# A change to a kernel

A Trainium2 kernel in raw Bass. Each change is traced through the code before it is run; then its result is given, and at the end why.

## The inputs

The reference program's inputs, by name, type and shape:

~~~text
x: float32 [6250, 256]
src: int32 [100000]
dst: int32 [100000]
edge_weight: float32 [100000]
L0_mix_W_qk: float32 [2, 256, 256]
L0_mix_b_qk: float32 [2, 256]
L0_mix_W_v: float32 [256, 256]
L0_mix_b_v: float32 [256]
L0_mix_gamma: float32 [256]
L0_mix_beta: float32 [256]
L0_ffn_gamma: float32 [256]
L0_ffn_beta: float32 [256]
L0_ffn_Wr: float32 [256, 8]
L0_ffn_br: float32 [8]
L0_ffn_W1: float32 [8, 256, 512]
L0_ffn_b1: float32 [8, 512]
L0_ffn_W2: float32 [8, 512, 256]
L0_ffn_b2: float32 [8, 256]
~~~

## The kernel

This version passes the check below. Parts that the changes do not touch are left out, as marked.

~~~python
from contextlib import ExitStack
import concourse.bass as bass
from concourse import mybir
F32 = mybir.dt.float32
BF16 = mybir.dt.bfloat16
I32 = mybir.dt.int32
U32 = mybir.dt.uint32
ALU = mybir.AluOpType
ACT = mybir.ActivationFunctionType
AX_X = mybir.AxisListType.X
P = 128
PI = 3.141592653589793
# ... lines 13 to 16 left out
def gnn_layer(nc, x, src, dst, edge_weight, W_qk, b_qk, W_v, b_v, bn_gamma, bn_beta,
# ... lines 18 to 43 left out
    HC = 9
    RC = 33
    NCH = HC + RC
    RB = 11
    PH = HL // BK
    CK = 3
    NGR, HG = NCH // CK, HC // CK
    HK, RK = 16, 10
    HS = HG * HK
    STEPS = HS + (NGR - HG) * RK
# ... lines 54 to 72 left out
    with ctx:
# ... lines 74 to 122 left out
        hrec = prep(HL, HREC, parts=HP)
        ends_f, ends_hi = [prep(PB + PH, parts=EP) for _ in range(2)]
        ends_hi16, ends_lo = [prep(PB + PH, dt=BF16, parts=EP) for _ in range(2)]
        col16 = R1[0:EP, NT * D:NT * D + P // 2].bitcast(BF16)
        slots, counted, upsum = [prep(NCH) for _ in range(3)]
        block_of = prep(NCH, dt=U32)
        h_arrays = [prep(HL, parts=HP) for _ in range(6)]
        w1s = R3[:, 0:NX * KB * H].rearrange("p (e k h) -> p e k h", e=NX, k=KB)
        w2s = R3[:, NX * KB * H:].rearrange("p (e k d) -> p e k d", e=NX, k=H // P)
        early_rows = Carve(R1)
        ends = early_rows(NB)
        junk = early_rows(G, NB, dt=BF16)
        rows = early_rows(G, BL)
        chunk = Carve(R1)
        turned_rows = chunk(KB, G * P)
        assert chunk.at <= early_rows.at
        chunk.at = early_rows.at
        recs = chunk(G, REC)
        fld = chunk(24, G)
        ahead_fld = chunk(6, G)
        Ot = chunk(G, D, dt=BF16)
        pos = chunk(2, G)
        cur = chunk(6, G)
        idx = chunk(2, G, dt=U32)
        tb16 = chunk(G, dt=BF16)
        last16 = chunk(G, dt=BF16)
        keep = chunk(G, KB)
        assert chunk.at <= 3 * 4 * D
        slotmask = chunk(P)
        hits = chunk(2 * G, P)
        seenat = chunk(2 * G, P, dt=BF16)
        othpart = chunk(G, P)
        LmI = chunk(G, P)
        Yt = chunk(G, P)
        Wc = chunk(G, P)
        Jt = chunk(G, P)
        chunk.at += (4 - G) * 14 * P
        at_both = chunk.at
        Both = chunk(G, D)
        chunk.at = at_both + 4 * D
        Bmat = chunk(G, D)
        Rt = chunk(G, D, dt=BF16)
        STm = chunk(G, D)
        GT = chunk(G, KB * P)
        Vs = chunk(D)
        ident2 = chunk(P)
        col0b = chunk(D, dt=BF16)
        found_at = Carve(R1)
        found_at.at = 3 * 4 * D
        events_r = found_at(RC, BK * REC)
        events_h = found_at(HC, BK * HREC)
        assert found_at.at <= 6 * 4 * D
        at_pick = found_at.at
        past_r, mask_r, picked_r = found_at(RB, BK + 1), found_at(RB, BK), found_at(RB, REC, BK)
        assert found_at.at <= at_both
        found_at.at = at_pick
        past_h, mask_h, picked_h = found_at(HC, BK + 1), found_at(HC, BK), found_at(HC, HREC, BK)
        assert found_at.at <= at_both
        found_at.at = at_pick
        gam_T, pair_T = found_at(P, parts=NCH), found_at(P, parts=NCH)
        gam_row = found_at(NCH + 1, parts=1)
        carried = found_at(2, parts=NCH)
        found_at.at = at_both
        words_h, words_r = found_at(HC, HREC), found_at(RC, REC)
        ab_of = found_at(2, NCH)
        a_of, b_of = ab_of[:, 0, :], ab_of[:, 1, :]
        w_lo, w_hi, t_of, t_at, not_t, rank, is_pair, second, valid, ahead_by, span, same, both_in, factor_of, cos_of, sin_of, sign_of, less_of = [found_at(NCH) for _ in range(18)]
        assert found_at.at <= at_both + 4 * D
        soft = Carve(R4)
        xng = [soft(4, D) for _ in range(3)]
        wk, wv, Pacc, wq, wqT, bn = [soft(KB, D) for _ in range(6)]
        bvB = soft(D)
        addrow = Pacc.rearrange("p k d -> p (k d)")[:, 0:DC]
        addhi = Pacc.rearrange("p k d -> p (k d)")[:, DC:DC + DC // 2].bitcast(BF16)
        turned0 = soft(KB, D)
        swapper = turned0[:, 1, P:D]
        for free in (wqT, bn, turned0):
            flat_free = free.rearrange("p k d -> p (k d)")
            h_arrays += [flat_free[0:HP, HL * i:HL * (i + 1)] for i in range(4 if free is turned0 else 6)]
        (hi_raw, hj_raw, h_theta, h_i, h_j, h_turn, h_part, h_lo, h_hi, h_same, h_pair, h_one, h_tag, h_cont, h_last, h_incl,
         h_sign, h_sin, h_cos, h_ss, h_a, h_b) = h_arrays
        h_less, h_prod, h_rest, h_last_row = h_turn, h_part, h_i, h_j
        tabled = Carve(R4)
        RING, RING_G = 6, 2
        onehot = tabled(RING, D, dt=BF16)
        placed = tabled(RING_G * CK, 2 + WIDE * HK, dt=BF16)
        ranked = tabled(RING_G, CK * HK, dt=BF16)
        matched = tabled(2, CK * (CK + 1) // 2 * P, dt=BF16)
        before = tabled(CK * P)
        parts = tabled(NCH, WIDE, dt=BF16)
        rows16 = tabled(NCH, dt=BF16)
        col1b = tabled(D, dt=BF16)
        rest_of = tabled(2, NCH)
        assert tabled.at <= 11 * D
        table = Carve(R4)
        AB = table(2, KB, STEPS)
        Tc, Tm, Tb = [table(KB, STEPS) for _ in range(3)]
        hist3 = table(KB, 3, STEPS + 1)
        cells = table(KB, NGR)
        over = table(KB, NGR)
        flat_Tm, flat_Tb = Tm.rearrange("p k s -> p (k s)"), Tb.rearrange("p k s -> p (k s)")
        eqk = flat_Tm[:, 0:2 * HS].rearrange("p (g k) -> p g k", g=2)
        got = flat_Tb[:, 0:4 * HS].rearrange("p (g w k) -> p g w k", g=2, w=2)
        assert table.at <= 11 * D
        late = Carve(R4)
        xt = [late(4, D) for _ in range(2)]
        squares = late(4, D)
        PT, lam = [squares[:, 2 * i:2 * i + 2, :] for i in range(2)]
        Lleft = squares[:, 3, 0:G * P // 2].rearrange("p (g n) -> p g n", g=G)
        moe = Carve(R2)
        b2B = moe(NX, D)
        w1c = [moe(KB, H) for _ in range(2)]
        xm = [moe(DM) for _ in range(2)]
        xmT = [moe(D) for _ in range(2)]
        hT = [moe(H // P, P) for _ in range(2)]
        yb = [moe(D) for _ in range(2)]
        rebuilt = [moe(D) for _ in range(2)]
        firsts = [moe(D) for _ in range(2)]
        b2t = [moe(D) for _ in range(2)]
        blend = [moe(D) for _ in range(2)]
        ident = sb("ident", [P, P])
        identb = sb("identb", [P, P], BF16)
        tri = sb("tri", [P, P])
        trib = sb("trib", [P, P], BF16)
        ones = sb("ones", [P, P])
        onesb = sb("onesb", [P, P], BF16)
        col0 = sb("col0", [P, D])
        col1 = sb("col1", [P, P])
        prow = sb("prow", [P, 1])
        prow1 = sb("prow1", [P, 1])
        allow = sb("allow", [P, 1])
        slotnum = sb("slotnum", [P, G])
        sought = sb("sought", [P, G])
        odd = sb("odd", [P, 1])
        even = sb("even", [P, 1])
        turned_sign = sb("turned_sign", [P, 1])
        below = sb("below", [P, 1])
        prow2 = sb("prow2", [P, 1])
        rawpos = sb("rawpos", [P, G])
        always = sb("always", [P, G])
        slotkey = sb("slotkey", [P, G])
        sums4 = sb("sums4", [P, 4])
        sums3 = sb("sums3", [P, 3])
        beyond = sb("beyond", [P, 1])
        c255 = sb("c255", [EP, 1])
        total2 = sb("total2", [P, 1])
        padrec = sb("padrec", [P, 2 * REC])
        bad = sb("bad", [P, 9])
        neutral = sb("neutral", [P, 12])
        ab = sb("ab", [P, G, 2])
        abo = sb("abo", [P, G, 2])
        mixab = sb("mixab", [P, 4, G])
        flush = sb("flush", [P, 2, KB])
        calm = sb("calm", [P, 2, KB])
        seen = sb("seen", [P, 2, G])
        found = sb("found", [P, G])
        Mrot = sb("Mrot", [P, KB, D])
        comb = sb("comb", [P, KB, DC])
        small = sb("small", [P, 16])
        unread = sb("unread", [P, 8])
        bq_c = sb("bq_c", [P, KB])
        bk_c = sb("bk_c", [P, KB])
        bng_c = sb("bng_c", [P, KB])
        bnb_c = sb("bnb_c", [P, KB])
        gam_c = sb("gam_c", [P, KB])
        bet_c = sb("bet_c", [P, KB])
        wr_s = sb("wr_s", [P, KB, NX])
# ... lines 290 to 407 left out
        assert cells_of(2 * HG - 1)[1] + 2 + WIDE * RK <= 512 and cells_of(NGR - 1)[1] + 2 + WIDE * RK <= 512
        SPANS = ((0, HG, 0), (HG, 2 * HG, HS), (2 * HG, NGR, HS + HG * RK))
# ... lines 410 to 415 left out
        def by_vector(c):
            return c % 4 == 3
# ... lines 418 to 848 left out
        def _(act):
# ... lines 850 to 981 left out
            def onehot_rows(c, m):
                if c == 0:
                    act.wait_ge(S["edge_dve"], PLACED)
                    act.wait_ge(S["mix_psum"], NG12 + 1)
                if c >= RING:
                    act.wait_ge(S["T_psum"], c - RING + 1)
                nc.scalar.activation(onehot[:, c % RING, :], col0[:, :], ACT.Abs, bias=not_t[:, c:c + 1]).then_inc(S["abs_own"], 1)
                act.wait_ge(S["abs_own"], m)
                nc.scalar.activation(onehot[:, c % RING, :], onehot[:, c % RING, :], ACT.Relu, bias=1.0, scale=-1.0).then_inc(S["onehot_ok"], 1)
            for c in range(NCH):
                if not by_vector(c):
                    onehot_rows(c, c + 1 - c // 4)
# ... lines 994 to 1124 left out
        def _(dve):
# ... lines 1126 to 1495 left out
            def onehot_rows(c):
                if c >= RING:
                    dve.wait_ge(S["T_psum"], c - RING + 1)
                TS(onehot[:, c % RING, :], col1b, t_of[:, c:c + 1], None, ALU.is_equal).then_inc(S["onehot_dve"], 1)
            def mark_ranks(g):
                K = ranks_of(g)
                dve.wait_ge(S["rank_own"], CK * (g + 1))
                TT(ranked[:, g % RING_G, 0:CK * K].rearrange("p (c k) -> p c k", c=CK), over_tiles(col0[:, 0:K], CK),
                   rank[:, CK * g:CK * (g + 1)].rearrange("p (c a) -> p c a", a=1).broadcast_to([P, CK, K]), ALU.is_equal).then_inc(S["ranked_own"], 1)
            def place_events(g):
                K, at = ranks_of(g), g % RING_G * CK
                dve.wait_ge(S["ranked_own"], g + 1)
                if g >= RING_G:
                    dve.wait_ge(S["T_psum"], CK * (g - RING_G + 1))
                TT(placed[:, at:at + CK, 2:2 + WIDE * K].rearrange("p c (w k) -> p c w k", w=WIDE),
                   ranked[:, g % RING_G, 0:CK * K].rearrange("p (c a k) -> p c a k", c=CK, a=1).broadcast_to([P, CK, WIDE, K]),
                   parts[:, CK * g:CK * (g + 1), :].rearrange("p c (w a) -> p c w a", a=1).broadcast_to([P, CK, WIDE, K]), ALU.mult).then_inc(S["placed_ok"], 1)
            def build_composites():
                tl = el
                dve.wait_ge(S["T_psum"], NCH)
                for span in SPANS:
                    g0, g1, s0 = span
                    K, view = ranks_of(g0), cells_view(span)
                    nc.vector.tensor_copy(cells[:, :, g0:g1], view[:, :, :, 0])
                    for w in range(2):
                        last = nc.vector.tensor_reduce(AB[:, w, :, s0:s0 + (g1 - g0) * K].rearrange("p b (g k) -> p b g k", k=K),
                                                       view[:, :, :, 2 + 3 * K * w:2 + 3 * K * (w + 1)].rearrange("p b g (t k) -> p b g k t", t=3), AX_X, ALU.add)
                tl(last)
                A, Bv = AB[:, 0], AB[:, 1]
                TS(over[:, :, 0:HG], cells[:, :, 0:HG], HK + 0.5, None, ALU.is_gt)
                tl(TS(over[:, :, HG:NGR], cells[:, :, HG:NGR], RK + 0.5, None, ALU.is_gt))
                nc.vector.tensor_reduce(bad[:, 5:6], over.rearrange("p b g -> p (b g)"), AX_X, ALU.add).then_inc(S["pair_dve"], 1)
                nc.vector.memset(hist3[:, :, 0, 0], 1.0)
                nc.vector.memset(hist3[:, :, 1, 0], 0.0)
                for g0, g1, s0, s1, K in ((0, HG, 0, HS, HK), (HG, NGR, HS, STEPS, RK)):
                    n = g1 - g0
                    TT(Tm[:, :, s0:s1].rearrange("p b (g k) -> p b g k", k=K),
                       col0[:, 0:K].rearrange("p (b g k) -> p b g k", b=1, g=1).broadcast_to([P, KB, n, K]),
                       cells[:, :, g0:g1].rearrange("p b (g k) -> p b g k", k=1).broadcast_to([P, KB, n, K]), ALU.is_ge)
                TS(Tc, A, 3.0, None, ALU.is_ge)
                tl(STT(Tb, A, 3.0, A, ALU.is_lt, ALU.mult))
                tl(TT(Tm, Tm, Tb, ALU.add))
                TT(hist3[:, :, 2, 0:HS], Tc[:, :, 0:HS], Bv[:, :, 0:HS], ALU.mult)
                tl(STT(Tb, A, 3.0, Bv, ALU.is_lt, ALU.mult))
                for kb in range(KB):
                    nc.vector.tensor_tensor_scan(hist3[:, kb, 0, 1:STEPS + 1], Tm[:, kb, :], Tc[:, kb, :], 1.0, ALU.mult, ALU.add)
                    last = nc.vector.tensor_tensor_scan(hist3[:, kb, 1, 1:STEPS + 1], Tm[:, kb, :], Tb[:, kb, :], 0.0, ALU.mult, ALU.add)
                last.then_inc(S["pair_dve"], 1)
                dve.wait_ge(S["edge_pe"], OVERS)
                tl(nc.vector.tensor_reduce(bad[:, 7:8], bank[6][:, 0:KB], AX_X, ALU.add))
                tl(TT(bad[:, 7:8], bad[:, 7:8], bad[:, 0:1], ALU.add))
                tl(TS(bad[:, 8:9], bad[:, 7:8], 0.5, None, ALU.is_gt))
                TS(n_groups_i[:, :], bad[0:1, 8:9], float(RAWS), 1.0, ALU.mult, ALU.add).then_inc(S["ngroups"], 1)
                for h, gs in enumerate(HALVES):
                    m, at = len(gs), slice(gs[0], gs[-1] + 1)
                    dve.wait_ge(S["edge_pe"], (U_A, U_B)[h])
                    u = bank[2 + h][:, 0:3 * HS * m].rearrange("p (g w k) -> p g w k", g=m, w=3)
                    tl(TT(eqk[:, 0:m], u[:, :, 2, :], slotkey[:, at].rearrange("p (g a) -> p g a", a=1).broadcast_to([P, m, HS]), ALU.is_equal))
                    tl(TT(got[:, 0:m], u[:, :, 0:2, :], eqk[:, 0:m].rearrange("p g (a k) -> p g a k", a=1).broadcast_to([P, m, 2, HS]), ALU.mult))
                    tl(nc.vector.tensor_reduce(ab[:, at, :], got[:, 0:m], AX_X, ALU.add))
                dve.sem_inc(S["pair_dve"], 1)
                TT(mixab[:, 0, :], cs, ab[:, :, 1], ALU.mult)
                tl(TT(cs, cs, ab[:, :, 0], ALU.mult))
                dve.wait_ge(S["edge_pe"], SWAPPED)
                abo = bank[5][:, 0:2 * G].rearrange("p (g w) -> p g w", w=2)
                TT(mixab[:, 1, :], co, abo[:, :, 1], ALU.mult)
                tl(TT(co, co, abo[:, :, 0], ALU.mult))
                tl(TT(cz, mixab[:, 0, :], mixab[:, 1, :], ALU.add))
                slow = bad[:, 8:9].bitcast(U32)
                tl(nc.vector.copy_predicated(fld[:, 2:5, :].rearrange("p a g -> p (a g)"), slow.broadcast_to([P, 3 * G]), neutral[:, 0:3 * G]))
                nc.vector.tensor_copy(flush[:, 0, :], hist3[:, :, 0, STEPS])
                tl(nc.vector.tensor_copy(flush[:, 1, :], hist3[:, :, 1, STEPS]))
                tl(nc.vector.copy_predicated(flush[:, :, :].rearrange("p a k -> p (a k)"), slow.broadcast_to([P, 2 * KB]), calm[:, :, :].rearrange("p a k -> p (a k)")))
                dve.sem_inc(S["pair_dve"], 1)
            mix_step(NG12 - 2)
            for kb in range(KB):
                last = nc.vector.tensor_copy(Mrot[:, kb, kb * P:(kb + 1) * P], ident[:, :])
            last.then_inc(S["M_ready"], 1)
            dve.wait_ge(S["xn_ready"], NG12 + 1)
            pick_head()
            mix_step(NG12 - 1)
            event_rows()
            mix_step(NG12)
            weighted_sum(NG12)
            nc.vector.tensor_copy(rows16, t_of)
            nc.vector.memset(placed[:, :, 0:2], 1.0)
            nc.vector.memset(before[:, 0:(CK - 1) * P], 1.0)
            TS(before[:, (CK - 1) * P:CK * P], col0[:, 0:P], prow[:, :], None, ALU.is_lt)
            el(TS(col1b, col0[:, :], 1.0, None, ALU.add))
            event_factors()
            rank_rows(0)
            scan_factors()
            rank_rows(1)
            scan_chunks()
            rank_rows(2)
            rescale()
# ... lines 1592 to 1598 stand in the diff
                    if g < NGR:
# ... lines 1600 to 1609 stand in the diff
                    find_hits(0, range(G))
                    find_latest(0)
                    mark_latest(0)
                    for kb in range(KB):
                        last = TS(turned_rows[:, kb, :], spread_into(0)[:, 0:G * P], (prow1, prow2)[kb][:, :], None, ALU.is_equal)
                    last.then_inc(S["pair_dve"], 1)
            build_composites()
            own_reads(0)
            other_part(0)
            build_L(0)
            dve.wait_ge(S["M_ready"], 1)
            dve.wait_ge(S["mix_acc"], NG12 + 1)
            dve.sem_inc(S["M_done"], 1)
            dve.wait_ge(S["empty_group"], 1)
            first_guess(0)
            find_last(0)
            n = dve.value_load(n_groups_i[0:1, 0:1], min_val=1, max_val=4 * NE)
            with loop(dve, 0, n) as k:
                k1 = k + 1
                factor(k, 0)
                swap(k)
                take_fields(k1)
                targets_rows(k)
                other_rows(k)
                find_hits(k1, (0, 1))
                factor(k, 1)
                apply_m(k, 0)
                find_hits(k1, HALVES[1])
                factor(k, 2)
                find_latest(k1)
                apply_m(k, 1)
                factor(k, 3)
                mark_latest(k1)
                apply_m(k, 2)
                factor(k, 4)
                own_reads(k1)
                other_part(k1)
                build_L(k1)
                factor(k, 5)
                rows_read(k)
                find_last(k1)
                kept(k)
                first_guess(k1)
            link = own
            dve.wait_ge(S["wload"], 16 * 10)
            for kb in range(KB):
                last = TS(wrg[:, kb, :], wr_s[:, kb, :], gam_c[:, kb:kb + 1], None, ALU.mult)
            last.then_inc(S["wrg_ok"], 1)
            link(nc.vector.reciprocal(rsum[:, :], ssum[:, :]))
            dve.wait_ge(S["mix_acc"], NG12 + 1)
            for kb in range(KB):
                last = TS(Pacc[:, kb, :], Pacc[:, kb, :], rsum[:, kb:kb + 1], None, ALU.mult)
            link(last)
            dve.sem_inc(S["pn_ok"], 1)
            pl = own
            pl(nc.vector.memset(comb[:, :, AVG:DC], 0.0))
            pl(nc.vector.memset(addparts[:, :], 0.0))
            dve.wait_ge(S["pe"], 2)
            link(nc.vector.tensor_copy(PT, bank[0].rearrange("p (a b) -> p a b", a=KB)))
            dve.sem_inc(S["pT_ok"], 1)
            apply_m(n, 0)
            link(nc.vector.tensor_copy(wqT, bank[1].rearrange("p (a b) -> p a b", a=KB)))
            pl(nc.vector.memset(addrow[:, D + NX:DC], 0.0))
            dve.wait_ge(S["pe"], 3)
            for kb in range(KB):
                last = TT(lam[:, kb, :], bank[2][:, kb * D:(kb + 1) * D], bvB[:, :], ALU.add)
            link(last)
            for kb in range(KB):
                last = nc.vector.bn_stats(lamstats[:, kb, :], lam[:, kb, :])
            link(last)
            for kb in range(KB):
                last = nc.vector.bn_aggr(mvl[:, kb, :], lamstats[:, kb, :])
            link(last)
            link(nc.vector.tensor_copy(small[:, 6:8], mvl[:, :, 1]))
            dve.sem_inc(S["lamstats_ok"], 1)
            apply_m(n, 1)
            dve.wait_ge(S["act"], 7)
            link(nc.vector.reciprocal(small[:, 8:10], small[:, 4:6]))
            link(TT(small[:, 8:10], small[:, 8:10], bng_c[:, :], ALU.mult))
            for kb in range(KB):
# ... lines 1690 to 1902 left out
        def _(pe):
# ... lines 1904 to 2082 left out
            def put_events(c):
# ... lines 2084 to 2087 left out
                pe.wait_ge(S["onehot_dve"] if by_vector(c) else S["onehot_ok"], (c + 1) // 4 if by_vector(c) else c + 1 - c // 4)
                for kb in range(KB):
                    last = mm(bank[2 * half + kb][:, at:at + w], onehot[:, c % RING, kb * P:(kb + 1) * P], placed[:, c % (RING_G * CK), 0:w],
# ... lines 2091 to 2098 left out
            for g in range(NGR):
# ... lines 2100 to 2103 left out
                if g + 2 < NGR:
# ... lines 2105 to 2307 left out
~~~

## The check

Each version is built for the chip and then run in the instruction-level simulator with its race detector on. The run must end, and the outputs must be finite and agree with the reference within bounds. A version can fail by a data race, a semaphore race, a deadlock, NaN or inf, wrong values, a read of memory that it has not written, or a refusal by the build. The simulator fills memory that was never written with NaN and refuses most reads of bytes that still belong to an earlier tile.

## Change 1, to the kernel above

~~~diff
--- before.py
+++ after.py
@@ -1592,7 +1592,6 @@
             onehot_rows(3)
             scaled_back()
             part_events()
-            mark_ranks(0)
             for g in range(1, NGR + 1):
                 for i in range(CK):
                     c = CK * g + i
@@ -1600,10 +1599,8 @@
                         rank_rows(c)
                         if by_vector(c + 2) and c + 2 < NCH:
                             onehot_rows(c + 2)
-                    if i == 0:
-                        place_events(g - 1)
-                if g < NGR:
-                    mark_ranks(g)
+                    if i < 2:
+                        (mark_ranks, place_events)[i](g - 1)
                 if g == 8:
                     el(STT(slotmask, col0[:, 0:P], below[:, :], col1[:, :], ALU.is_lt, ALU.mult))
                     take_fields(0)
~~~

### Trace

1. Hunks in order.
 - Hunk 1 drops `mark_ranks(0)` ahead of the group loop: `ranked[:, 0]`, a wait on `rank_own`, an increment of `ranked_own`.
 - Hunk 2 drops `place_events(g - 1)` at `i == 0` and `mark_ranks(g)` at the end of the trip. It adds `mark_ranks(g - 1)` at `i == 0` and `place_events(g - 1)` at `i == 1`. Touched: `ranked`, `placed`, and the semaphores `rank_own`, `ranked_own`, `placed_ok`, `T_psum`. Shapes and index formulas inside the helpers do not change.

2. Constants: HC = 9, RC = 33, so NCH = 42. CK = 3 gives NGR = 14. RING = 6 and RING_G = 2. `by_vector(c)` holds for c = 3, 7, 11, 15, and so on.

3. Is every group still marked and placed once? g runs from 1 to 14, so `g - 1` runs from 0 to 13 for both helpers. At g = 14 the rank and one-hot work is skipped by `if g < NGR:`, while the tuple line stays outside that guard and still runs `mark_ranks(13)` and `place_events(13)`. The totals of `ranked_own` and `placed_ok` stay at 14 each.

4. Does `mark_ranks(g - 1)` find its ranks? It waits `rank_own >= CK * g`. At g = 1 that is 3, and `rank_rows(0)`, `(1)`, `(2)` are issued earlier. At g = 4 it is 12, from chunks 0 to 11. The body of `rank_rows` is left out; the name and the unchanged count suggest one increment per chunk. The extra `rank_rows(3g)` issued first only raises a `>=` wait's count.

5. Is `ranked` reused too early? `mark_ranks(g)` writes slot g % 2, last read by `place_events(g - 2)`. In the new order `place_events(g - 2)` comes one whole trip earlier on the same vector queue, and before `mark_ranks(g)` the queue waits in `place_events(g - 1)` for `ranked_own >= g`, the increment of `mark_ranks(g - 1)`, which is issued after that read. `place_events(g)` then waits `ranked_own >= g + 1`, which covers its own read. The slot distance is no shorter than before.

6. Can `place_events` itself wait too long? For group 3 it waits `T_psum >= CK * (3 - 2 + 1)` = 6, which is groups 0 and 1. Those are placed by then, so its own wait is satisfiable.

7. The neighbour that now precedes it is `onehot_rows(c + 2)`. It waits `T_psum >= c' - RING + 1` with c' = c + 2, which means chunks 0 to c' - 6 have been put. With c = 3g + i, the last chunk needed is 3g + i - 4.
 - i = 0 needs chunk 3g - 4, in group g - 2, placed in the previous trip.
 - i = 1 needs chunk 3g - 3, the first of group g - 1.
 - i = 2 needs chunk 3g - 2, also in group g - 1.
 The question is whether group g - 1 is placed before the i = 1 wait. It used to be, at i = 0; now `place_events(g - 1)` is issued after the i = 1 one-hot call.

8. First trips by hand.
 - g = 1: c + 2 = 5, 6, 7. Chunk 7 at i = 2 waits T_psum >= 2, inside group 0, placed at i = 1. It passes.
 - g = 2: c + 2 = 8, 9, 10; none belongs to the vector engine.
 - g = 3: c + 2 = 11 at i = 0 waits T_psum >= 6, groups 0 and 1, both placed. It passes.
 - g = 4: c + 2 = 14 at i = 0 is not a vector chunk, and `mark_ranks(3)` runs. At i = 1, c = 13 and c + 2 = 15, so `onehot_rows(15)` waits T_psum >= 10.

9. Can T_psum reach 10 there? `build_composites` waits T_psum for NCH = 42, and `place_events` counts CK per group, so the count is one per chunk. Ten means `put_events(9)` has finished. Its `mm` reads `placed[:, c % (RING_G * CK), 0:w]` at slot 3, which must hold group 3. Its wait on the placed rows lies among lines left out, but that product is written only by `place_events(3)`, whose `placed_ok` increment is the signal for it. So far groups 0, 1 and 2 are placed, chunks 0 to 8, and T_psum stops at 9.

10. `place_events(3)` sits behind `onehot_rows(15)` on the same vector queue. The vector engine waits for the tensor engine's chunk 9, and the tensor engine waits for group 3 from the vector engine. Nothing else in the printed code raises T_psum. The same pattern would recur at g = 8 and g = 12 (c + 2 = 27 and 39).

11. Weighing: the marking move holds up, and slot reuse stays ordered. The placing move closes a cycle at g = 4 that does not depend on timing. The forecast is a deadlock, with one unseen link being the tensor engine's wait on `placed_ok`; without it chunk 9 would read group 1's stale rows.

Verdict before the run: it deadlocks (chance of passing: 3 in 100).

### Result

The version deadlocked.

~~~text
DeadlockException: Deadlock detected!
simulate(): machine quiescent with 18 timeline(s) still parked — deadlock:
  core 0 I-131: parked on SemWait { wait: SyncWait { sync_type: semaphore, id: 167, ant_name: Some("s_ngroups"), wait_mode: sem_ge_imm, wait_value: Some(1), wait_reg: None }, receive_overhead_ns: 0 }
  core 0 I-2018: parked on SemWait { wait: SyncWait { sync_type: semaphore, id: 229, ant_name: Some("s_T_psum"), wait_mode: sem_ge_imm, wait_value: Some(11), wait_reg: None }, receive_overhead_ns: 8 }
  core 0 I-3443: parked on SemWait { wait: SyncWait { sync_type: semaphore, id: 229, ant_name: Some("s_T_psum"), wait_mode: sem_ge_imm, wait_value: Some(10), wait_reg: None }, receive_overhead_ns: 7 }
[cut]
~~~

## Why change 1 failed

Another version passed the same check. Against the failing version:

~~~diff
--- before.py
+++ after.py
@@ -203,7 +203,7 @@
          h_sign, h_sin, h_cos, h_ss, h_a, h_b) = h_arrays
         h_less, h_prod, h_rest, h_last_row = h_turn, h_part, h_i, h_j
         tabled = Carve(R4)
-        RING, RING_G = 6, 2
+        RING, RING_G = 7, 2
         onehot = tabled(RING, D, dt=BF16)
         placed = tabled(RING_G * CK, 2 + WIDE * HK, dt=BF16)
         ranked = tabled(RING_G, CK * HK, dt=BF16)
@@ -1597,8 +1597,8 @@
                     c = CK * g + i
                     if g < NGR:
                         rank_rows(c)
-                        if by_vector(c + 2) and c + 2 < NCH:
-                            onehot_rows(c + 2)
+                        if by_vector(c + 1) and c + 1 < NCH:
+                            onehot_rows(c + 1)
                     if i < 2:
                         (mark_ranks, place_events)[i](g - 1)
                 if g == 8:
~~~

At g = 4, i = 1 the vector queue calls `onehot_rows(c + 2)` with c = 13, before `place_events(g - 1)`. For chunk 15 it runs `dve.wait_ge(S["T_psum"], c - RING + 1)`, 15 - 6 + 1 = 10. Only groups 0 to 2, chunks 0 to 8, are placed, so T_psum stops at 9: chunk 9 needs `placed` rows that `place_events(3)` writes, next on the same stuck queue. I-3443, parked on 10, is likely this wait. I-2018, parked on 11, is likely the activation queue's `onehot_rows(16)`: 16 - 6 + 1. I-131, on s_ngroups, likely waits for the later `n_groups_i` write.

The rule is the code's: an in-order queue must not wait for a count that needs its own later instruction. In the passing kernel `place_events(g - 1)` stood at `i == 0`, ahead of that call.

The repair cures it. With `RING` 7 the wait is 9; with `c + 1`, chunk 15 is built at i = 2, after `place_events(3)`. By the arithmetic either alone suffices (each alone not run). A chip would be harmed too: the semaphore cycle stands in the program itself, and it would hang (not run).

The trace in hindsight. The forecast was right. Steps 8 to 10 decided it: chunk 15 waits for 10, while three placed groups give 9; the message prints the value 10. The repeats at g = 8 and 12, chunks 27 and 39, recount correctly. One false count: step 5 says `place_events(g - 2)` comes "one whole trip earlier"; `mark_ranks(g)` is issued in trip g + 1 and `place_events(g - 2)` in trip g - 1, two trips apart, which leaves its conclusion standing. Step 4 guessed at the unseen body of `rank_rows`. Step 9 rested on the left-out wait on `placed_ok`; the deadlock agrees with that wait, since the alternative in step 11, chunk 9 reading stale rows, would have let T_psum reach 10.

To carry over. When a producer call is moved later within an in-order queue, recompute the value of each wait that now precedes it, per trip, against what the queue has already produced; here the miss appears first at g = 4.
